# A change to a kernel

A Trainium2 kernel in raw Bass. Each change is traced through the code before it is run; then its result is given, and at the end why.

## The inputs

The reference program's inputs, by name, type and shape:

~~~text
L0_attn_inputs: float32 [16, 512, 128]
L0_attn_Wq: float32 [128, 128]
L0_attn_bq: float32 [128]
L0_ffn_phi_w: float32 [2048, 128]
L0_ffn_phi_b: float32 [2048]
L0_ffn_expert_w: float32 [64, 128, 128]
L0_ffn_expert_b: float32 [64, 128]
L1_attn_W_in: float32 [128, 128]
L1_attn_W_ig: float32 [128, 128]
L1_attn_b_ig: float32 [128]
L1_attn_W_rg: float32 [128, 128]
L1_attn_b_rg: float32 [128]
L1_attn_lam: float32 [128]
L1_attn_W_out: float32 [128, 128]
L1_attn_h0: float32 [1, 1, 128]
L1_attn_norm_w: float32 [128]
L1_ffn_W_r: float32 [128, 128]
L1_ffn_W_k: float32 [128, 128]
L1_ffn_W_v: float32 [128, 128]
L1_ffn_mu_r: float32 [128]
L1_ffn_mu_k: float32 [128]
~~~

## The kernel

This version passes the check below. Parts that the changes do not touch are left out, as marked.

~~~python
from contextlib import ExitStack
import concourse.bass as bass
import concourse.mybir as mybir
import numpy as np
F32 = mybir.dt.float32
F32R = mybir.dt.float32r
BF16 = mybir.dt.bfloat16
ALU = mybir.AluOpType
ACT = mybir.ActivationFunctionType
AX_X = mybir.AxisListType.X
P = 128
TILE = 128
BANK = 512
PE, ACTE, DVE, POOL, SP = "tensor", "scalar", "vector", "gpsimd", "sync"
V_BQ, V_BIG, V_BRG, V_LAM, V_H0, V_NORM, V_MUR, V_MUK = range(8)
W_Q, W_IN, W_IG, W_RG, W_OUT, W_R, W_K, W_V = range(8)
class Stage:
    def __init__(self, sem, producer, inc=1, credit=0):
        self.sem, self.producer, self.inc, self.credit = sem, producer, inc, credit
    def after(self, unit):
        return (unit + 1) * self.inc + self.credit
class Steps:
    def __init__(self, engine, name):
        self.engine, self.name = engine, name
    def __call__(self, who, make, waits=(), done=None):
        if who != self.name:
            return
        for stage, unit in waits:
            value = stage.after(unit)
            if isinstance(value, int) and value <= stage.credit:
                continue
            self.engine.wait_ge(stage.sem, value)
        instruction = make(self.engine)
        if done is not None:
            instruction.then_inc(done.sem, done.inc)
def build(nc, t):
    TOK = t["x"].shape[0]
    NT = TOK // TILE
    SLOTS = t["phiT"].shape[1]
    NEXP = t["expert_b"].shape[0]
    NP = SLOTS // NEXP
    HALVES = 2
    HS = SLOTS // HALVES
    HN = NEXP // HALVES
    SEQ = 512
    NB = TOK // SEQ
    TPB = SEQ // TILE
    CH = SLOTS // P
    EPC = P // NP
    G = 2 * NP
    assert HN == NP == 32 and HS == 2 * BANK and SEQ == BANK
    root = ExitStack()
    def sb(stack, name, shape, dt=F32):
        return stack.enter_context(nc.sbuf_tensor(name, shape, dt))
    def psum(stack, name, shape, dt=F32):
        return stack.enter_context(nc.psum_tensor(name, shape, dt))
    def stage(name, producer, inc=1, credit=0):
        return Stage(root.enter_context(nc.semaphore(name)), producer, inc, credit)
    def phase(program, stages=()):
        with nc.Block() as block:
            for name, part in ((SP, block.sync), (PE, block.tensor), (ACTE, block.scalar), (DVE, block.vector),
                               (POOL, block.gpsimd)):
                def engine_part(engine, name=name):
                    for s in stages:
                        if s.credit and s.producer == name:
                            engine.sem_inc(s.sem, s.credit)
                    program(Steps(engine, name), engine)
                part(engine_part)
    with root:
        XT = sb(root, "xn_transposed", [P, NT, 2, TILE], F32R)
        PHI = sb(root, "phi_transposed", [P, 2, SLOTS], F32R)
        LSE = sb(root, "lse_over_experts", [3 * NP, TOK], BF16)
        YHI = sb(root, "expert_out_high", [P, CH, P], F32R)
        YLO = sb(root, "expert_out_low", [P, CH, P], F32R)
        WRAW = sb(root, "weights", [P, 8, P])
        WHI = sb(root, "weights_high", [P, 4, P], F32R)
        WLO = sb(root, "weights_low", [P, 4, P], F32R)
        VEC = sb(root, "vectors", [P, 8])
        VX = sb(root, "derived_vectors", [P, 8])
        PHIB = sb(root, "phi_bias_by_slot", [P, CH])
        IDENT = sb(root, "identity", [P, P])
        IDENTB = sb(root, "identity_bf16", [P, P], BF16)
        MEAN = sb(root, "ones_over_width", [P, P])
        MINUS_P = sb(root, "minus_slot_pick", [3 * NP, P], BF16)
        EPS = sb(root, "epsilons", [P, 4])
        def hi_f32(ap):
            return ap.bitcast(F32)
        XND = nc.dram_tensor("xn_rows", (TOK, P), F32).ap()
        xnd = XND.rearrange("(n p) d -> p n d", p=P)
        both = ExitStack()
        SM = sb(both, "slot_max", [P, HALVES, NT, NP])
        SS = sb(both, "slot_sum", [P, HALVES, NT, NP])
        XTT = sb(both, "x_tilde", [P, SLOTS])
        front = ExitStack()
        BIAS3 = sb(front, "phi_bias_parts", [3, SLOTS], BF16)
        ONES3 = sb(front, "ones3", [3, TILE], BF16)
        S1M = sb(front, "shift_experts", [G, HS], F32R)
        S2M = sb(front, "shift_experts_to_slots", [G, HS], F32R)
        with ExitStack() as ph:
            XN = [SM[:, :, :, :].rearrange("q h t p -> q (h t p)").rearrange("q (n d) -> q n d", d=P),
                  SS[:, :, :, :].rearrange("q h t p -> q (h t p)").rearrange("q (n d) -> q n d", d=P)]
            xn = lambda k: XN[k // (NT // 2)][:, k % (NT // 2), :]
            phi_raw = XTT
            brow = sb(ph, "bias_row", [1, SLOTS])
            bpart = sb(ph, "bias_part", [1, 3, SLOTS], BF16)
            shifts = [sb(ph, f"shift_raw{k}", [G, HS]) for k in range(2)]
            stats = sb(ph, "stats", [P, NT, 6])
            mv = sb(ph, "mean_var", [P, NT, 2])
            std = sb(ph, "std", [P, NT])
            rstd = sb(ph, "rstd", [P, NT])
            lam2 = sb(ph, "lam_work", [P, 8])
            tp = [psum(ph, f"tp{k}", [P, BANK]) for k in range(2)]
            s_x = [stage(f"p0_x{k}", SP, 16) for k in range(4)]
            s_w = stage("p0_weights", SP, 16)
            s_b = stage("p0_bias", SP, 16)
            s_b3 = stage("p0_bias_parts", SP, 16)
            s_phi = stage("p0_phi", SP, 16)
            s_xnd = stage("p0_xn_stored", SP, 16)
            s_id = stage("p0_identity", POOL)
            s_dve = stage("p0_vector", DVE)
            s_std = stage("p0_std", ACTE)
            s_bn = stage("p0_stats", DVE)
            s_nrm = stage("p0_normalised", DVE)
            s_tp = stage("p0_transposed", PE)
            s_hi = stage("p0_high", ACTE)
            s_lo = stage("p0_low", DVE)
            s_lam = stage("p0_lam", ACTE)
            QX = NT // 4
            def phase0(op, eng):
                for k in range(4):
                    op(SP, lambda e, k=k: e.dma_start(
                        XN[k // 2][:, k % 2 * QX:(k % 2 + 1) * QX, :],
                        t["x"].rearrange("(n p) d -> p n d", p=P)[:, k * QX:(k + 1) * QX, :]), done=s_x[k])
                op(ACTE, lambda e: e.dma_start(phi_raw[:, :], t["phiT"]), done=s_phi)
                op(ACTE, lambda e: e.dma_start(brow[:, :], t["phi_b"]), done=s_b)
                op(ACTE, lambda e: e.dma_start(WRAW[:, :, :], t["weights"]), done=s_w)
                op(ACTE, lambda e: e.dma_start(VEC[:, :], t["vectors"]), done=s_w)
                op(ACTE, lambda e: e.dma_start(PHIB[:, :], t["phi_b_cols"]), done=s_w)
                made = [0]
                def pattern(dst, fill, step):
                    op(POOL, lambda e: e.affine_select(out=dst, in_=dst, compare_op=ALU.not_equal, fill=fill,
                                                       base=0, pattern=step, channel_multiplier=1),
                       [(s_id, made[0] - 1)], s_id)
                    made[0] += 1
                for dst in (IDENT, IDENTB, *shifts, MINUS_P):
                    op(POOL, lambda e, dst=dst: e.memset(dst[:, :], 0.0), done=s_id)
                    made[0] += 1
                pattern(IDENT[:, :], 1.0, [[-1, P]])
                pattern(IDENTB[:, :], 1.0, [[-1, P]])
                for m, rows, fill, step in ((shifts[0], 0, -1.0, [[-1, HN], [0, NP]]),
                                            (shifts[1], 0, 1.0, [[-1, HN], [0, NP]]),
                                            (shifts[1], HN, -1.0, [[0, HN], [-1, NP]])):
                    pattern(m[rows:rows + 32, :].rearrange("r (n p) -> r n p", p=NP), fill, step)
                for part in range(3):
                    pattern(MINUS_P[part * NP:(part + 1) * NP, :].rearrange("r (j p) -> r j p", p=NP),
                            -1.0, [[0, EPC], [-1, NP]])
                n = [0]
                def vec(make, waits=(), chain=True):
                    op(DVE, make, list(waits) + ([(s_dve, n[0] - 1)] if chain and n[0] else []), s_dve)
                    n[0] += 1
                vec(lambda e: e.memset(MEAN[:, :], 1.0 / P), chain=False)
                vec(lambda e: e.memset(ONES3[:, :], 1.0), chain=False)
                vec(lambda e: e.memset(EPS[:, 0:1], 1e-5), chain=False)
                vec(lambda e: e.memset(EPS[:, 1:2], 1e-6), chain=False)
                vec(lambda e: e.memset(EPS[:, 2:3], 1e-8), chain=False)
                vec(lambda e: e.memset(EPS[:, 3:4], 0.0), chain=False)
                eps_ready = n[0] - 1
                for k in range(NT):
                    op(DVE, lambda e, k=k: e.bn_stats(stats[:, k, :], xn(k)), [(s_x[k // QX], 0)], s_bn)
                for k in range(NT):
                    op(DVE, lambda e, k=k: e.bn_aggr(mv[:, k, :], stats[:, k, :]), [(s_bn, k)], s_bn)
                op(ACTE, lambda e: e.activation(std[:, :], mv[:, :, 1], ACT.Sqrt, bias=EPS[:, 0:1]),
                   [(s_bn, 2 * NT - 1), (s_dve, eps_ready)], s_std)
                vec(lambda e: e.reciprocal(rstd[:, :], std[:, :]), [(s_std, 0)], chain=False)
                rstd_ready = n[0] - 1
                def group(g):
                    for j in range(TPB):
                        k = g * TPB + j
                        op(DVE, lambda e, k=k: e.tensor_scalar(
                            xn(k), xn(k), mv[:, k, 0:1], rstd[:, k:k + 1],
                            ALU.subtract, ALU.mult), [(s_dve, rstd_ready)], s_nrm)
                    for j in range(TPB):
                        k = g * TPB + j
                        op(PE, lambda e, k=k, j=j: e.transpose(
                            tp[g % 2][:, j * TILE:(j + 1) * TILE], xn(k), IDENT[:, :]),
                           [(s_nrm, k), (s_id, 5), (s_lo, g - 2)], s_tp)
                    view = tp[g % 2][:, :].rearrange("p (n k) -> p n k", k=TILE)
                    tiles = slice(g * TPB, (g + 1) * TPB)
                    op(ACTE, lambda e: e.activation(XT[:, tiles, 0, :], view, ACT.Copy),
                       [(s_tp, (g + 1) * TPB - 1)], s_hi)
                    op(DVE, lambda e: e.tensor_tensor(XT[:, tiles, 1, :], view, hi_f32(XT[:, tiles, 0, :]),
                                                      ALU.subtract), [(s_hi, g)], s_lo)
                for g in range(NB):
                    group(g)
                for k in range(4):
                    op(SP, lambda e, k=k: e.dma_start(
                        xnd[:, k * QX:(k + 1) * QX, :], XN[k // 2][:, k % 2 * QX:(k % 2 + 1) * QX, :]),
                       [(s_nrm, (k + 1) * QX - 1)], s_xnd)
                for raw, dst in zip(shifts, (S1M, S2M)):
                    vec(lambda e, raw=raw, dst=dst: e.tensor_copy(dst[:, :], raw[:, :]), [(s_id, made[0] - 1)])
                vec(lambda e: e.tensor_copy(PHI[:, 0, :], phi_raw[:, :]), [(s_phi, 0)])
                vec(lambda e: e.tensor_tensor(PHI[:, 1, :], phi_raw[:, :], hi_f32(PHI[:, 0, :]), ALU.subtract))
                vec(lambda e: e.tensor_copy(WHI[:, :, :], WRAW[:, 0:4, :]), [(s_w, 2)])
                vec(lambda e: e.tensor_tensor(WLO[:, :, :], WRAW[:, 0:4, :], hi_f32(WHI[:, :, :]), ALU.subtract))
                vec(lambda e: e.tensor_copy(bpart[:, 0, :], brow[:, :]), [(s_b, 0)])
                vec(lambda e: e.tensor_tensor(brow[:, :], brow[:, :], bpart[:, 0, :], ALU.subtract))
                vec(lambda e: e.tensor_copy(bpart[:, 1, :], brow[:, :]))
                vec(lambda e: e.tensor_tensor(bpart[:, 2, :], brow[:, :], bpart[:, 1, :], ALU.subtract))
                bias_ready = n[0] - 1
                for part in range(3):
                    op(SP, lambda e, part=part: e.dma_start(BIAS3[part:part + 1, :], bpart[:, part, :]),
                       [(s_dve, bias_ready)], s_b3)
                vec(lambda e: e.tensor_scalar(WRAW[:, W_OUT, :], WRAW[:, W_OUT, :], VEC[:, V_NORM:V_NORM + 1], None,
                                              ALU.mult))
                vec(lambda e: e.tensor_scalar(VX[:, 0:1], VEC[:, V_BIG:V_BIG + 1], 0.5, None, ALU.mult))
                vec(lambda e: e.tensor_scalar(VX[:, 1:2], VEC[:, V_BRG:V_BRG + 1], 0.5, None, ALU.mult))
                vec(lambda e: e.tensor_scalar(VX[:, 3:5], VEC[:, V_MUR:V_MUK + 1], -1.0, 1.0, ALU.mult, ALU.add))
                op(ACTE, lambda e: e.activation(lam2[:, 0:1], VEC[:, V_LAM:V_LAM + 1], ACT.Exp, scale=-1.0),
                   [(s_w, 2)], s_lam)
                vec(lambda e: e.tensor_scalar(lam2[:, 1:2], lam2[:, 0:1], 1.0, None, ALU.add), [(s_lam, 0)])
                vec(lambda e: e.reciprocal(lam2[:, 2:3], lam2[:, 1:2]))
                vec(lambda e: e.tensor_scalar(lam2[:, 4:5], lam2[:, 2:3], 1e-8, None, ALU.add))
                lam_ready = n[0] - 1
                op(ACTE, lambda e: e.activation(lam2[:, 3:4], lam2[:, 4:5], ACT.Ln), [(s_dve, lam_ready)], s_lam)
                vec(lambda e: e.tensor_scalar(VX[:, 2:3], lam2[:, 3:4], 4.0, None, ALU.mult), [(s_lam, 1)])
                op(SP, lambda e: e.nop(), [(s_b3, 2), (s_xnd, 3)])
            phase(phase0)
        with ExitStack() as ph:
            xs = [sb(ph, f"xs{b}", [P, 2, TILE], F32R) for b in range(2)]
            xns = [sb(ph, f"xns{b}", [P, P]) for b in range(2)]
            mx = [sb(ph, f"mx{b}", [P, G]) for b in range(2)]
            mr = [sb(ph, f"mr{b}", [P, G], F32R) for b in range(2)]
            mt = [sb(ph, f"mt{b}", [G, TILE], F32R) for b in range(2)]
            ed = [sb(ph, f"ed{b}", [P, HS]) for b in range(2)]
            ec = [sb(ph, f"ec{b}", [P, HS]) for b in range(2)]
# ... lines 236 to 238 left out
            rz = [sb(ph, f"rz{b}", [P, HN]) for b in range(2)]
            lg = [psum(ph, f"lg{b}", [P, HS]) for b in range(2)]
            acc = [psum(ph, f"acc{k}", [P, BANK]) for k in range(2)]
            tr = [psum(ph, f"tr{b}", [G, TILE]) for b in range(2)]
            s_xs = [stage(f"p1_xs{b}", SP, 16) for b in range(2)]
            s_xns = [stage(f"p1_xns{b}", SP, 16) for b in range(2)]
            s_l = [stage(f"p1_logits{k}", PE) for k in range(2)]
            s_mx = stage("p1_max", DVE)
# ... lines 247 to 251 left out
            s_s2 = [stage(f"p1_shift2{k}", PE) for k in range(2)]
            s_ec = [stage(f"p1_exp_slots{k}", ACTE) for k in range(2)]
            s_zd = stage("p1_expert_sum", DVE)
            s_rz = stage("p1_expert_sum_inverse", DVE)
            s_cs = stage("p1_slot_half_sum", POOL)
            s_sm = stage("p1_slot_shift_kept", ACTE)
            s_dd = [stage(f"p1_dispatch{k}", POOL) for k in range(2)]
            s_ss = stage("p1_slot_sum", DVE)
            s_xa = [stage(f"p1_x_tilde{k}", PE) for k in range(2)]
            s_ev = stage("p1_x_tilde_copied", ACTE)
            def by_parity(s, u, b):
                class Halved:
                    sem, credit = s[b].sem, 0
                    after = staticmethod(lambda _: (u - b) // 2 * 16 + 16 if isinstance(u, int)
                                         else (u - b) * 8 + 16)
                return (Halved, 0)
            def slot(op, h, u, v, first, last, u_ok=True, v_ok=True, w_ok=True, xs_ok=True):
                a = h * NT + u
                b, c = v, 1 - v
                half = h * HS
                if xs_ok:
                    op(SP, lambda e: e.dma_start(hi_f32(xs[c][:, :, :]), hi_f32(
                        XT[:, bass.ds(u + 1, 1), :, :].rearrange("q o a k -> q (o a) k"))),
                       [(s_l[1], a - 1)], s_xs[c])
                if v_ok:
                    op(SP, lambda e: e.dma_start(xns[c][:, :], XND[bass.ds((u - 1) * TILE, TILE), :]),
                       [(s_xa[1], a - 3)], s_xns[c])
                def logits(k):
                    cols = slice(half + k * BANK, half + (k + 1) * BANK)
                    out = lg[b][:, k * BANK:(k + 1) * BANK]
                    op(PE, lambda e: e.matmul(out, ONES3[:, :], BIAS3[:, cols], start=True, stop=False),
                       [(s_ec[k], a - 2)])
                    op(PE, lambda e: e.matmul(out, xs[b][:, 0, :], PHI[:, 0, cols], start=False, stop=False),
                       [by_parity(s_xs, a, b)])
                    op(PE, lambda e: e.matmul(out, xs[b][:, 0, :], PHI[:, 1, cols], start=False, stop=False))
                    op(PE, lambda e: e.matmul(out, xs[b][:, 1, :], PHI[:, 0, cols], start=False, stop=True),
                       done=s_l[k])
                def shift(k, matrix, waits, done):
                    cols = slice(k * BANK, (k + 1) * BANK)
                    op(PE, lambda e: e.matmul(lg[c][:, cols], mt[c][:, :], matrix[:, cols], start=False, stop=True,
                                              skip_group_check=True), waits, done)
                def x_tilde(k):
                    cols = slice(k * BANK, (k + 1) * BANK)
                    op(PE, lambda e: e.matmul(acc[k][:, :], xns[b][:, :], dd[b][:, cols], start=first, stop=last,
                                              skip_group_check=True),
                       [by_parity(s_xns, a - 2, b), (s_dd[k], a - 2)] + ([(s_ev, 2 * h - 1)] if first else []),
                       s_xa[k])
                if u_ok:
                    logits(0)
                if v_ok:
                    op(PE, lambda e: e.matmul(tr[c][:, :], hi_f32(mr[c][:, :]), IDENT[:, :], start=True, stop=True),
                       [(s_mm, a - 1), (s_mt, a - 3)], s_tr)
                if u_ok:
# ... lines 305 to 315 left out
                if v_ok:
                    op(ACTE, lambda e: e.activation(mt[c][:, :], tr[c][:, :], ACT.Copy),
                       [(s_tr, a - 1), (s_s2[1], a - 3)], s_mt)
                    for k in range(2):
                        cols = slice(k * BANK, (k + 1) * BANK)
                        op(ACTE, lambda e, k=k, cols=cols: e.activation(ed[c][:, cols], lg[c][:, cols], ACT.Exp),
                           [(s_s1[k], a - 1), (s_dd[k], a - 3), (s_zd, a - 3)], s_ed[k])
                    for k in range(2):
# ... lines 324 to 332 left out
                def bank_max(k):
                    op(DVE, lambda e: e.tensor_reduce(
                        mx[b][:, k * HN // 2:(k + 1) * HN // 2],
                        lg[b][:, k * BANK:(k + 1) * BANK].rearrange("q (n p) -> q n p", p=NP), AX_X, ALU.max),
                       [(s_l[k], a), (s_mm, a - 2)], s_mx)
# ... lines 338 to 382 left out
        with ExitStack() as ph:
# ... lines 384 to 389 left out
            EG = 8
# ... lines 391 to 407 left out
                def vec(make, waits=()):
                    op(DVE, make, waits, s_v)
                    nv[0] += 1
                    return (s_v, nv[0] - 1)
                def act(make, waits=()):
                    op(ACTE, make, waits, s_a)
                    na[0] += 1
                    return (s_a, na[0] - 1)
                def pe(make, waits=()):
                    op(PE, make, waits, s_p)
                    npe[0] += 1
                    return (s_p, npe[0] - 1)
                def load_experts(g):
                    op(SP, lambda e: e.dma_start(ew[g % 2][:, :, :], t["expert_w"][:, g * EG:(g + 1) * EG, :]),
                       [ys[(g - 1) * EG // EPC - 1]] if g >= 2 else (), s_ewg[g % 2])
# ... lines 423 to 501 left out
        with ExitStack() as ph:
            RC = 2
# ... lines 504 to 509 left out
            B = {n: sb(ph, "b_" + n, [P, SEQ]) for n in names}
            XP = sb(ph, "xn1", [P, SEQ + 1])
            R = {n: sb(ph, "r_" + n, [P, SEQ], F32R) for n in ("qh", "ql", "vh", "vl", "xh", "xl")}
# ... lines 513 to 516 left out
            yac = psum(ph, "yac", [P, SEQ])
            at = [psum(ph, f"at{k}", [P, SEQ]) for k in range(2)]
            lp = [psum(ph, f"lp{k}", [P, SEQ]) for k in range(3)]
            c_l = stage("c_logits", PE)
            c_e = stage("c_exp", ACTE)
# ... lines 522 to 525 left out
            def once(name, producer, inc=1, credit=1):
                s = stage(name, producer, inc, credit)
                side.append(s)
                return s
            y_c = once("y_copied", ACTE)
            ALL = dict(
                q_p=PE, q_f=ACTE, q_h=DVE, q_l=DVE, v_p=PE, v_h=ACTE, v_l=DVE,
                o_c=ACTE,
                xr_dma=SP, out_dma=SP,
                t_y=ACTE, u_y=DVE, us=POOL, res=DVE, mn=PE, xc=DVE, sq=ACTE, vr=PE, ln=ACTE, rs=ACTE, xn=DVE,
                xh=DVE, xl=DVE, p_r=PE, p_i=PE, p_x=PE, t_r=ACTE, t_i=ACTE, a=ACTE, ix=DVE, a2=ACTE, om=DVE,
                sl=ACTE, sr=ACTE, gt=DVE, hh=DVE, hq=ACTE, hm=PE, hl=ACTE, hr=ACTE, po=PE, o1=DVE,
                wr=POOL, wk=POOL, xr=DVE, xk=DVE, pr=PE, pk=PE, tr2=ACTE, kr=ACTE, ka=ACTE, pv=PE, f1=DVE,
                tf=ACTE, f2=DVE, f3=DVE, f4=DVE)
            FOUR = dict(s=PE, m=DVE, n=DVE, x=ACTE, z=DVE, p=DVE, w=PE, k=PE, kh=ACTE, kl=DVE)
            S4 = {n: stage("a_" + n, who) for n, who in FOUR.items()}
            S = {n: once("b_" + n, who, credit=16 if who == SP else 1, inc=16 if who == SP else 1)
                 for n, who in ALL.items()}
            def tiles_of(i, part):
                return XT[:, bass.ds(i * TPB, TPB), part, :]
            def chunk_logits(op, i, c):
                g = i * CH + c
                cols = slice(c * P, (c + 1) * P)
                out = lgp[c % 2][:, :]
                op(PE, lambda e: e.matmul(out, MINUS_P[:, :], LSE[:, bass.ds(i * SEQ, SEQ)], start=True, stop=False),
                   [(c_e, g - 2)])
                op(PE, lambda e: e.matmul(out, PHI[:, 0, cols], tiles_of(i, 0), start=False, stop=False))
                op(PE, lambda e: e.matmul(out, PHI[:, 0, cols], tiles_of(i, 1), start=False, stop=False))
                op(PE, lambda e: e.matmul(out, PHI[:, 1, cols], tiles_of(i, 0), start=False, stop=True), done=c_l)
                op(ACTE, lambda e: e.activation(cf[c % 2][:, :], out, ACT.Exp, bias=PHIB[:, c:c + 1]),
                   [(c_l, g), (c_s, g - 2)], c_e)
                op(DVE, lambda e: e.tensor_copy(chi[c % RC][:, :], cf[c % 2][:, :]),
                   [(c_e, g), (c_y, g - RC)], c_h)
                op(DVE, lambda e: e.tensor_tensor(clo[c % RC][:, :], cf[c % 2][:, :], hi_f32(chi[c % RC][:, :]),
                                                  ALU.subtract), [(c_h, g)], c_s)
            def chunk_y(op, i, c):
                g = i * CH + c
                op(PE, lambda e: e.matmul(yac[:, :], YHI[:, c, :], chi[c % RC][:, :], start=c == 0, stop=False),
                   [(c_h, g)] + ([(y_c, i - 1)] if c == 0 else []))
                op(PE, lambda e: e.matmul(yac[:, :], YLO[:, c, :], chi[c % RC][:, :], start=False, stop=False))
                op(PE, lambda e: e.matmul(yac[:, :], YHI[:, c, :], clo[c % RC][:, :], start=False, stop=c == CH - 1),
                   [(c_s, g)], c_y)
            def three(op, out, w, hi, lo, waits, done):
                op(PE, lambda e: e.matmul(out, WHI[:, w, :], hi(), start=True, stop=False), waits)
                op(PE, lambda e: e.matmul(out, WHI[:, w, :], lo(), start=False, stop=False))
                op(PE, lambda e: e.matmul(out, WLO[:, w, :], hi(), start=False, stop=True), done=done)
            def attention(op, i):
                j = lambda n, back=0: (S[n], i - back)
                q = lambda n, k, back=0: (S4[n], (i - back) * TPB + k)
                scale = float(P) ** -0.5
                def project():
                    three(op, at[0][:, :], W_Q, lambda: tiles_of(i, 0), lambda: tiles_of(i, 1), [j("o_c", 1)], S["q_p"])
                    op(ACTE, lambda e: e.activation(B["qf"][:, :], at[0][:, :], ACT.Identity,
                                                    bias=VEC[:, V_BQ:V_BQ + 1]), [j("q_p"), j("v_p", 1)], S["q_f"])
                    op(DVE, lambda e: e.tensor_copy(R["qh"][:, :], B["qf"][:, :]), [j("q_f"), q("s", TPB-1, 1)], S["q_h"])
                    op(DVE, lambda e: e.tensor_tensor(R["ql"][:, :], B["qf"][:, :], hi_f32(R["qh"][:, :]),
                                                      ALU.subtract), [j("q_h")], S["q_l"])
                def values():
                    for k in range(TPB):
                        cols = slice(k * TILE, (k + 1) * TILE)
                        op(PE, lambda e, cols=cols: e.transpose(at[1][:, cols], B["qf"][:, cols], IDENT[:, :]),
                           [j("q_f"), q("kl", TPB-1, 1)] if k == 0 else (), S["v_p"] if k == TPB - 1 else None)
                    op(ACTE, lambda e: e.activation(R["vh"][:, :], at[1][:, :], ACT.Copy), [j("v_p"), q("w", TPB-1, 1)], S["v_h"])
                    op(DVE, lambda e: e.tensor_tensor(R["vl"][:, :], at[1][:, :], hi_f32(R["vh"][:, :]), ALU.subtract),
                       [j("v_h")], S["v_l"])
                def scores(r):
                    rows = slice(r * TILE, (r + 1) * TILE)
                    bank = at[r % 2][:, :]
                    free = [j("q_f"), j("v_l"), q("x", 0), q("x", 1)]
# ... lines 595 to 600 left out
                    E = B[f"e{r}"][:, :]
# ... lines 602 to 608 left out
                def turn(k):
                    keys = slice(k * TILE, (k + 1) * TILE)
                    for r in range(TPB):
                        op(PE, lambda e, r=r: e.transpose(at[1][:, r * TILE:(r + 1) * TILE], B[f"e{r}"][:, keys],
                                                          IDENT[:, :]),
                           [q("p", r)] + ([q("x", 3) if k == 0 else q("kl", k - 1)] if r == 0 else []),
                           S4["k"] if r == TPB - 1 else None)
                    op(ACTE, lambda e: e.activation(pth[k % 2][:, :], at[1][:, :], ACT.Copy),
                       [q("k", k), q("w", k-2) if k >= 2 else q("w", k+2, 1)], S4["kh"])
                    op(DVE, lambda e: e.tensor_tensor(ptl[k % 2][:, :], at[1][:, :], hi_f32(pth[k % 2][:, :]),
                                                      ALU.subtract), [q("kh", k)], S4["kl"])
                def weigh(k):
                    keys = slice(k * TILE, (k + 1) * TILE)
                    for n, (v, pt_, after) in enumerate(((R["vh"], pth, "kh"), (R["vl"], pth, "kh"),
                                                         (R["vh"], ptl, "kl"))):
                        op(PE, lambda e, v=v, pt_=pt_, n=n: e.matmul(
                            at[0][:, :], v[:, keys], pt_[k % 2][:, :], start=k == 0 and n == 0,
                            stop=k == TPB - 1 and n == 2),
                           [q(after, k)] + ([j("v_l"), q("x", 2)] if k == 0 and n == 0 else []),
                           S4["w"] if n == 2 else None)
                def finish():
                    op(ACTE, lambda e: e.activation(B["st"][:, :], at[0][:, :], ACT.Copy),
                       [q("w", TPB-1), (S["us"], i - 1)], S["o_c"])
                def group(*pieces):
                    return lambda: [piece() for piece in pieces]
                return [project, values, lambda: scores(0), lambda: scores(1), lambda: scores(2), lambda: scores(3),
# ... lines 635 to 637 left out
            def layer1(op, i):
# ... lines 639 to 641 left out
                x_prev = XP[:, 0:SEQ]
                def tt(who, out, a, b, f, waits, done):
                    op(who, lambda e: e.tensor_tensor(out[:, :], a[:, :], b[:, :], f), waits, S[done])
                def af(out, in_, func, waits, done, **kw):
                    op(ACTE, lambda e: e.activation(out[:, :], in_[:, :], func, **kw), waits, S[done])
                def residual():
                    op(SP, lambda e: e.dma_start(B["xraw"][:, :], t["xT"][:, bass.ds(i * SEQ, SEQ)]),
                       [j("res", 1)], S["xr_dma"])
                    op(DVE, lambda e: e.scalar_tensor_tensor(B["x1"][:, :], B["ty"][:, :], 0.5, B["xraw"][:, :],
                                                             ALU.mult, ALU.add),
                       [j("us"), j("xr_dma"), j("f4", 1)], S["res"])
                def norm_mean():
                    op(PE, lambda e: e.matmul(lp[0][:, :], MEAN[:, :], B["x1"][:, :], start=True, stop=True),
                       [j("res"), j("f1", 1), j("o1", 1)], S["mn"])
                    tt(DVE, B["xc"], B["x1"], lp[0], ALU.subtract, [j("mn")], "xc")
                    af(B["sq"], B["xc"], ACT.Square, [j("xc")], "sq")
                def norm_var():
                    op(PE, lambda e: e.matmul(lp[1][:, :], MEAN[:, :], B["sq"][:, :], start=True, stop=True),
                       [j("sq"), j("o1", 1), j("hl", 1)], S["vr"])
                    af(B["rs"], lp[1], ACT.Ln, [j("vr")], "ln", bias=one(EPS, 0))
                    af(B["rs"], B["rs"], ACT.Exp, [j("ln")], "rs", scale=-0.5)
                    op(DVE, lambda e: e.tensor_tensor(x_in, B["xc"][:, :], B["rs"][:, :], ALU.mult),
                       [j("rs"), j("wk", 1)], S["xn"])
                    op(DVE, lambda e: e.tensor_copy(R["xh"][:, :], x_in), [j("xn"), j("p_x", 1)], S["xh"])
                    op(DVE, lambda e: e.tensor_tensor(R["xl"][:, :], x_in, hi_f32(R["xh"][:, :]), ALU.subtract),
                       [j("xh")], S["xl"])
# ... lines 668 to 680 left out
                def mix():
                    for n, k, dst in ((0, V_MUR, "wr"), (1, V_MUK, "wk")):
                        op(POOL, lambda e, n=n: e.tensor_tensor(
                            B["xr" if n == 0 else "xk"][:, :], x_prev, one(VX, 3 + n).broadcast_to([P, SEQ]),
                            ALU.mult),
                           [j("xn"), (S["xr" if n == 0 else "xk"], i - 1)], S[dst])
                    for n, k, src, dst, fin in ((0, V_MUR, "xr", "xr", "pr"), (1, V_MUK, "xk", "xk", "pk")):
                        op(DVE, lambda e, k=k, src=src, dst=dst: e.scalar_tensor_tensor(
                            B[dst][:, :], x_in, one(VEC, k), B[src][:, :], ALU.mult, ALU.add),
                           [j("wr" if n == 0 else "wk"), (S[fin], i - 1)], S[dst])
                def ffn_in():
                    op(PE, lambda e: e.matmul(lp[0][:, :], WRAW[:, W_R, :], B["xr"][:, :], start=True, stop=True),
                       [j("xr"), j("t_i")], S["pr"])
                    af(B["f1"], lp[0], ACT.Tanh, [j("pr"), j("f4", 1)], "tr2", scale=0.5)
                    op(PE, lambda e: e.matmul(lp[2][:, :], WRAW[:, W_K, :], B["xk"][:, :], start=True, stop=True),
                       [j("xk"), j("t_r")], S["pk"])
                    af(B["kr"], lp[2], ACT.Relu, [j("pk")], "kr")
                    af(B["kr"], B["kr"], ACT.Square, [j("kr"), j("pv", 1)], "ka")
                def ffn_out():
                    op(PE, lambda e: e.matmul(lp[0][:, :], WRAW[:, W_V, :], B["kr"][:, :], start=True, stop=True),
                       [j("ka"), j("tr2")], S["pv"])
                    op(DVE, lambda e: e.scalar_tensor_tensor(B["kr"][:, :], B["f1"][:, :], 1.0, lp[0][:, :],
                                                             ALU.add, ALU.mult), [j("pv"), j("ka")], S["f1"])
                    af(B["xr"], B["kr"], ACT.Tanh, [j("f1"), j("pr")], "tf", scale=0.25)
                    op(DVE, lambda e: e.scalar_tensor_tensor(B["f1"][:, :], B["xr"][:, :], 1.0, B["kr"][:, :],
                                                             ALU.add, ALU.mult), [j("tf")], S["f2"])
                def silu_y():
                    af(B["ty"], yt, ACT.Tanh, [(y_c, i), j("res", 1)], "t_y", scale=0.5)
                    op(DVE, lambda e: e.scalar_tensor_tensor(B["ty"][:, :], B["ty"][:, :], 1.0, yt[:, :],
                                                             ALU.add, ALU.mult), [j("t_y")], S["u_y"])
                    tt(POOL, B["ty"], B["ty"], B["st"], ALU.mult, [j("u_y"), (S["o_c"], i)], "us")
                def recur():
                    af(B["a2"], B["a2"], ACT.Ln, [j("om")], "sl", bias=one(EPS, 1))
                    af(B["a2"], B["a2"], ACT.Exp, [j("sl")], "sr", scale=0.5)
                    op(DVE, lambda e: e.scalar_tensor_tensor(B["ti"][:, :], B["ti"][:, :], 0.5, B["a2"][:, :],
                                                             ALU.mult, ALU.mult), [j("sr"), j("ix")], S["gt"])
                    op(DVE, lambda e: e.tensor_tensor_scan(B["hh"][:, :], B["aa"][:, :], B["ti"][:, :],
                                                           one(VEC, V_H0), ALU.mult, ALU.add),
                       [j("gt"), j("a"), j("po", 1)], S["hh"])
                    af(B["sq"], B["hh"], ACT.Square, [j("hh"), j("vr")], "hq")
# ... lines 721 to 737 left out
            def table(op, name):
                op(ACTE, lambda e: e.preload_act_table_set(name))
            def y_copy(op, i):
                op(ACTE, lambda e: e.activation(yt[:, :], yac[:, :], ACT.Copy),
                   [(c_y, i * CH + CH - 1), (S["u_y"], i - 1)], y_c)
            def iteration(op, i, main=True, first=True, second=True):
                pieces = {c: [] for c in range(CH)}
                if main:
# ... lines 746 to 759 left out
                for c in range(CH):
                    if main:
                        chunk_logits(op, i, c)
                    if c >= 2 and main:
                        chunk_y(op, i, c - 2)
                    elif c < 2 and first:
                        chunk_y(op, i - 1, CH - 2 + c)
                        if c == 1:
                            y_copy(op, i - 1)
                    for piece in pieces[c]:
                        piece()
            def phase2(op, eng):
                op(DVE, lambda e: e.memset(XP[:, 0:1], 0.0), done=s_zero)
                op(POOL, lambda e: e.nop(), [(s_zero, 0)])
                iteration(op, 0, first=False, second=False)
                iteration(op, 1, second=False)
                with eng.Fori(2, NB) as i:
                    iteration(op, i)
                iteration(op, NB, main=False)
                iteration(op, NB + 1, main=False, first=False)
                op(SP, lambda e: e.nop(), [(S["out_dma"], NB - 1)])
            s_zero = stage("zero_column", DVE)
            phase(phase2, side)
def kernel(**inputs):
# ... lines 784 to 787 left out
    tokens, d = x.shape[0] * x.shape[1], x.shape[2]
    x = x.reshape(tokens, d)
    vectors = [a["L0_attn_bq"], a["L1_attn_b_ig"], a["L1_attn_b_rg"], a["L1_attn_lam"],
               a["L1_attn_h0"].reshape(-1), a["L1_attn_norm_w"], a["L1_ffn_mu_r"], a["L1_ffn_mu_k"]]
    weights = [a["L0_attn_Wq"], a["L1_attn_W_in"].T, a["L1_attn_W_ig"].T, a["L1_attn_W_rg"].T,
               a["L1_attn_W_out"].T, a["L1_ffn_W_r"].T, a["L1_ffn_W_k"].T, a["L1_ffn_W_v"].T]
    arrays = {
        "x": x,
        "xT": x.T,
        "phiT": a["L0_ffn_phi_w"].T,
        "phi_b": a["L0_ffn_phi_b"].reshape(1, -1),
        "phi_b_cols": a["L0_ffn_phi_b"].reshape(-1, P).T,
        "expert_w": a["L0_ffn_expert_w"].transpose(1, 0, 2),
        "expert_b": a["L0_ffn_expert_b"],
        "weights": np.stack(weights, axis=1),
        "vectors": np.stack(vectors, axis=1),
    }
    nc = bacc.Bacc("TRN2", target_bir_lowering=False, num_devices=1)
    feed, t = {}, {}
    for name, value in arrays.items():
        value = np.ascontiguousarray(value)
        feed[f"in_{name}"] = value
        t[name] = nc.dram_tensor(f"in_{name}", value.shape, mybir.dt.from_np(value.dtype), kind="ExternalInput").ap()
    t["out"] = nc.dram_tensor("out_t", (d, tokens), F32, kind="ExternalOutput").ap()
    build(nc, t)
    r = run_bass_kernel_spmd(nc, [feed], core_ids=[0])
    out = r.results[0]["out_t"]
    return np.ascontiguousarray(out.T).reshape(inputs["L0_attn_inputs"].shape)
~~~

## The check

Each version is built for the chip and then run in the instruction-level simulator with its race detector on. The run must end, and the outputs must be finite and agree with the reference within bounds. A version can fail by a data race, a semaphore race, a deadlock, NaN or inf, wrong values, a read of memory that it has not written, or a refusal by the build. The simulator fills memory that was never written with NaN and refuses most reads of bytes that still belong to an earlier tile.

## Change 1, to the kernel above

~~~diff
--- before.py
+++ after.py
@@ -77,12 +77,11 @@
         WLO = sb(root, "weights_low", [P, 4, P], F32R)
         VEC = sb(root, "vectors", [P, 8])
         VX = sb(root, "derived_vectors", [P, 8])
-        PHIB = sb(root, "phi_bias_by_slot", [P, CH])
         IDENT = sb(root, "identity", [P, P])
         IDENTB = sb(root, "identity_bf16", [P, P], BF16)
         MEAN = sb(root, "ones_over_width", [P, P])
         MINUS_P = sb(root, "minus_slot_pick", [3 * NP, P], BF16)
-        EPS = sb(root, "epsilons", [P, 4])
+        EPS = sb(root, "epsilons", [P, 5])
         def hi_f32(ap):
             return ap.bitcast(F32)
         XND = nc.dram_tensor("xn_rows", (TOK, P), F32).ap()
@@ -92,8 +91,6 @@
         SS = sb(both, "slot_sum", [P, HALVES, NT, NP])
         XTT = sb(both, "x_tilde", [P, SLOTS])
         front = ExitStack()
-        BIAS3 = sb(front, "phi_bias_parts", [3, SLOTS], BF16)
-        ONES3 = sb(front, "ones3", [3, TILE], BF16)
         S1M = sb(front, "shift_experts", [G, HS], F32R)
         S2M = sb(front, "shift_experts_to_slots", [G, HS], F32R)
         with ExitStack() as ph:
@@ -102,25 +99,32 @@
             xn = lambda k: XN[k // (NT // 2)][:, k % (NT // 2), :]
             phi_raw = XTT
             brow = sb(ph, "bias_row", [1, SLOTS])
-            bpart = sb(ph, "bias_part", [1, 3, SLOTS], BF16)
+            bone = sb(ph, "bias_factor", [1, P])
             shifts = [sb(ph, f"shift_raw{k}", [G, HS]) for k in range(2)]
             stats = sb(ph, "stats", [P, NT, 6])
             mv = sb(ph, "mean_var", [P, NT, 2])
             std = sb(ph, "std", [P, NT])
             rstd = sb(ph, "rstd", [P, NT])
+            nmr = sb(ph, "minus_mean_rstd", [P, NT])
             lam2 = sb(ph, "lam_work", [P, 8])
             tp = [psum(ph, f"tp{k}", [P, BANK]) for k in range(2)]
+            pc = [psum(ph, f"phi_mean{k}", [P, BANK]) for k in range(4)]
+            wc = psum(ph, "wq_mean", [P, P])
             s_x = [stage(f"p0_x{k}", SP, 16) for k in range(4)]
             s_w = stage("p0_weights", SP, 16)
             s_b = stage("p0_bias", SP, 16)
-            s_b3 = stage("p0_bias_parts", SP, 16)
+            s_pc = stage("p0_phi_mean", PE)
+            s_ps = stage("p0_phi_shifted", DVE)
+            s_ph = stage("p0_phi_high", ACTE)
+            s_pl = stage("p0_phi_low", POOL)
             s_phi = stage("p0_phi", SP, 16)
             s_xnd = stage("p0_xn_stored", SP, 16)
             s_id = stage("p0_identity", POOL)
             s_dve = stage("p0_vector", DVE)
             s_std = stage("p0_std", ACTE)
             s_bn = stage("p0_stats", DVE)
-            s_nrm = stage("p0_normalised", DVE)
+            s_nrm = stage("p0_normalised_vector", DVE)
+            s_nra = stage("p0_normalised_scalar", ACTE)
             s_tp = stage("p0_transposed", PE)
             s_hi = stage("p0_high", ACTE)
             s_lo = stage("p0_low", DVE)
@@ -135,7 +139,6 @@
                 op(ACTE, lambda e: e.dma_start(brow[:, :], t["phi_b"]), done=s_b)
                 op(ACTE, lambda e: e.dma_start(WRAW[:, :, :], t["weights"]), done=s_w)
                 op(ACTE, lambda e: e.dma_start(VEC[:, :], t["vectors"]), done=s_w)
-                op(ACTE, lambda e: e.dma_start(PHIB[:, :], t["phi_b_cols"]), done=s_w)
                 made = [0]
                 def pattern(dst, fill, step):
                     op(POOL, lambda e: e.affine_select(out=dst, in_=dst, compare_op=ALU.not_equal, fill=fill,
@@ -159,71 +162,108 @@
                     op(DVE, make, list(waits) + ([(s_dve, n[0] - 1)] if chain and n[0] else []), s_dve)
                     n[0] += 1
                 vec(lambda e: e.memset(MEAN[:, :], 1.0 / P), chain=False)
-                vec(lambda e: e.memset(ONES3[:, :], 1.0), chain=False)
+                vec(lambda e: e.memset(bone[:, :], -1.0 / P), chain=False)
                 vec(lambda e: e.memset(EPS[:, 0:1], 1e-5), chain=False)
                 vec(lambda e: e.memset(EPS[:, 1:2], 1e-6), chain=False)
                 vec(lambda e: e.memset(EPS[:, 2:3], 1e-8), chain=False)
                 vec(lambda e: e.memset(EPS[:, 3:4], 0.0), chain=False)
+                vec(lambda e: e.memset(EPS[:, 4:5], 1.0), chain=False)
                 eps_ready = n[0] - 1
-                for k in range(NT):
-                    op(DVE, lambda e, k=k: e.bn_stats(stats[:, k, :], xn(k)), [(s_x[k // QX], 0)], s_bn)
-                for k in range(NT):
-                    op(DVE, lambda e, k=k: e.bn_aggr(mv[:, k, :], stats[:, k, :]), [(s_bn, k)], s_bn)
-                op(ACTE, lambda e: e.activation(std[:, :], mv[:, :, 1], ACT.Sqrt, bias=EPS[:, 0:1]),
-                   [(s_bn, 2 * NT - 1), (s_dve, eps_ready)], s_std)
-                vec(lambda e: e.reciprocal(rstd[:, :], std[:, :]), [(s_std, 0)], chain=False)
-                rstd_ready = n[0] - 1
-                def group(g):
-                    for j in range(TPB):
+                rstd_ready = [0] * 4
+                def part(q):
+                    return slice(q * QX, (q + 1) * QX)
+                def statistics(q):
+                    base = 2 * QX * q
+                    for k in range(QX):
+                        op(DVE, lambda e, k=k: e.bn_stats(stats[:, q * QX + k, :], xn(q * QX + k)), [(s_x[q], 0)], s_bn)
+                    for k in range(QX):
+                        op(DVE, lambda e, k=k: e.bn_aggr(mv[:, q * QX + k, :], stats[:, q * QX + k, :]),
+                           [(s_bn, base + k)], s_bn)
+                    op(ACTE, lambda e: e.activation(std[:, part(q)], mv[:, part(q), 1], ACT.Sqrt, bias=EPS[:, 0:1]),
+                       [(s_bn, base + 2 * QX - 1), (s_dve, eps_ready)], s_std)
+                def inverse(q):
+                    vec(lambda e: e.reciprocal(rstd[:, part(q)], std[:, part(q)]), [(s_std, q)], chain=False)
+                    vec(lambda e: e.scalar_tensor_tensor(nmr[:, part(q)], mv[:, part(q), 0], -1.0, rstd[:, part(q)],
+                                                         ALU.mult, ALU.mult))
+                    rstd_ready[q] = n[0] - 1
+                def normalise(g):
+                    ready = [(s_dve, rstd_ready[g // 4])]
+                    for j in range(2):
                         k = g * TPB + j
                         op(DVE, lambda e, k=k: e.tensor_scalar(
-                            xn(k), xn(k), mv[:, k, 0:1], rstd[:, k:k + 1],
-                            ALU.subtract, ALU.mult), [(s_dve, rstd_ready)], s_nrm)
+                            xn(k), xn(k), mv[:, k, 0:1], rstd[:, k:k + 1], ALU.subtract, ALU.mult), ready, s_nrm)
+                        k = g * TPB + 2 + j
+                        op(ACTE, lambda e, k=k: e.activation(
+                            xn(k), xn(k), ACT.Identity, bias=nmr[:, k:k + 1], scale=rstd[:, k:k + 1]), ready, s_nra)
                     for j in range(TPB):
                         k = g * TPB + j
                         op(PE, lambda e, k=k, j=j: e.transpose(
                             tp[g % 2][:, j * TILE:(j + 1) * TILE], xn(k), IDENT[:, :]),
-                           [(s_nrm, k), (s_id, 5), (s_lo, g - 2)], s_tp)
+                           [(s_nrm if j < 2 else s_nra, 2 * g + j % 2), (s_id, 5), (s_lo, g - 2)], s_tp)
+                def split(g):
                     view = tp[g % 2][:, :].rearrange("p (n k) -> p n k", k=TILE)
                     tiles = slice(g * TPB, (g + 1) * TPB)
-                    op(ACTE, lambda e: e.activation(XT[:, tiles, 0, :], view, ACT.Copy),
+                    op(ACTE, lambda e: e.activation(XT[:, tiles, 0, :], view, ACT.Identity, bias=EPS[:, 4:5]),
                        [(s_tp, (g + 1) * TPB - 1)], s_hi)
-                    op(DVE, lambda e: e.tensor_tensor(XT[:, tiles, 1, :], view, hi_f32(XT[:, tiles, 0, :]),
-                                                      ALU.subtract), [(s_hi, g)], s_lo)
-                for g in range(NB):
-                    group(g)
+                    op(DVE, lambda e: e.scalar_tensor_tensor(XT[:, tiles, 1, :], view, 1.0, hi_f32(XT[:, tiles, 0, :]),
+                                                             ALU.add, ALU.subtract), [(s_hi, g)], s_lo)
+                for k in range(4):
+                    cols = slice(k * BANK, (k + 1) * BANK)
+                    op(PE, lambda e, k=k, cols=cols: e.matmul(pc[k][:, :], MEAN[:, :], phi_raw[:, cols],
+                                                              start=True, stop=False), [(s_phi, 0), (s_dve, 1)])
+                    op(PE, lambda e, k=k, cols=cols: e.matmul(pc[k][:, :], bone[:, :], brow[:, cols],
+                                                              start=False, stop=True), [(s_b, 0)], s_pc)
+                op(PE, lambda e: e.matmul(wc[:, :], MEAN[:, :], WRAW[:, W_Q, :], start=True, stop=True),
+                   [(s_w, 1)], s_pc)
+                def shift_phi():
+                    for k in range(4):
+                        cols = slice(k * BANK, (k + 1) * BANK)
+                        op(DVE, lambda e, k=k, cols=cols: e.tensor_tensor(
+                            phi_raw[:, cols], phi_raw[:, cols], pc[k][:, :], ALU.subtract), [(s_pc, k)], s_ps)
+                        op(ACTE, lambda e, cols=cols: e.activation(PHI[:, 0, cols], phi_raw[:, cols], ACT.Copy),
+                           [(s_ps, k)], s_ph)
+                        op(POOL, lambda e, cols=cols: e.tensor_tensor(
+                            PHI[:, 1, cols], phi_raw[:, cols], hi_f32(PHI[:, 0, cols]), ALU.subtract),
+                           [(s_ph, k), (s_id, made[0] - 1)], s_pl)
+                    op(DVE, lambda e: e.tensor_tensor(WRAW[:, W_Q, :], WRAW[:, W_Q, :], wc[:, :], ALU.subtract),
+                       [(s_pc, 4)], s_ps)
+                    op(ACTE, lambda e: e.activation(WHI[:, :, :], WRAW[:, 0:4, :], ACT.Copy), [(s_ps, 4)], s_ph)
+                    op(POOL, lambda e: e.tensor_tensor(WLO[:, :, :], WRAW[:, 0:4, :], hi_f32(WHI[:, :, :]),
+                                                       ALU.subtract), [(s_ph, 4)], s_pl)
+                statistics(0)
+                statistics(1)
+                inverse(0)
+                for g in range(NB + 1):
+                    if g == 2:
+                        shift_phi()
+                    if g % 4 == 2 and g < 8:
+                        statistics(g // 4 + 2)
+                    if g % 4 == 3 and g < 12:
+                        inverse(g // 4 + 1)
+                    if g < NB:
+                        normalise(g)
+                    if g > 0:
+                        split(g - 1)
                 for k in range(4):
                     op(SP, lambda e, k=k: e.dma_start(
                         xnd[:, k * QX:(k + 1) * QX, :], XN[k // 2][:, k % 2 * QX:(k % 2 + 1) * QX, :]),
-                       [(s_nrm, (k + 1) * QX - 1)], s_xnd)
+                       [(s_nrm, (k + 1) * QX // 2 - 1), (s_nra, (k + 1) * QX // 2 - 1)], s_xnd)
                 for raw, dst in zip(shifts, (S1M, S2M)):
                     vec(lambda e, raw=raw, dst=dst: e.tensor_copy(dst[:, :], raw[:, :]), [(s_id, made[0] - 1)])
-                vec(lambda e: e.tensor_copy(PHI[:, 0, :], phi_raw[:, :]), [(s_phi, 0)])
-                vec(lambda e: e.tensor_tensor(PHI[:, 1, :], phi_raw[:, :], hi_f32(PHI[:, 0, :]), ALU.subtract))
-                vec(lambda e: e.tensor_copy(WHI[:, :, :], WRAW[:, 0:4, :]), [(s_w, 2)])
-                vec(lambda e: e.tensor_tensor(WLO[:, :, :], WRAW[:, 0:4, :], hi_f32(WHI[:, :, :]), ALU.subtract))
-                vec(lambda e: e.tensor_copy(bpart[:, 0, :], brow[:, :]), [(s_b, 0)])
-                vec(lambda e: e.tensor_tensor(brow[:, :], brow[:, :], bpart[:, 0, :], ALU.subtract))
-                vec(lambda e: e.tensor_copy(bpart[:, 1, :], brow[:, :]))
-                vec(lambda e: e.tensor_tensor(bpart[:, 2, :], brow[:, :], bpart[:, 1, :], ALU.subtract))
-                bias_ready = n[0] - 1
-                for part in range(3):
-                    op(SP, lambda e, part=part: e.dma_start(BIAS3[part:part + 1, :], bpart[:, part, :]),
-                       [(s_dve, bias_ready)], s_b3)
                 vec(lambda e: e.tensor_scalar(WRAW[:, W_OUT, :], WRAW[:, W_OUT, :], VEC[:, V_NORM:V_NORM + 1], None,
-                                              ALU.mult))
+                                              ALU.mult), [(s_w, 1)])
                 vec(lambda e: e.tensor_scalar(VX[:, 0:1], VEC[:, V_BIG:V_BIG + 1], 0.5, None, ALU.mult))
                 vec(lambda e: e.tensor_scalar(VX[:, 1:2], VEC[:, V_BRG:V_BRG + 1], 0.5, None, ALU.mult))
                 vec(lambda e: e.tensor_scalar(VX[:, 3:5], VEC[:, V_MUR:V_MUK + 1], -1.0, 1.0, ALU.mult, ALU.add))
                 op(ACTE, lambda e: e.activation(lam2[:, 0:1], VEC[:, V_LAM:V_LAM + 1], ACT.Exp, scale=-1.0),
-                   [(s_w, 2)], s_lam)
+                   [(s_w, 1)], s_lam)
                 vec(lambda e: e.tensor_scalar(lam2[:, 1:2], lam2[:, 0:1], 1.0, None, ALU.add), [(s_lam, 0)])
                 vec(lambda e: e.reciprocal(lam2[:, 2:3], lam2[:, 1:2]))
                 vec(lambda e: e.tensor_scalar(lam2[:, 4:5], lam2[:, 2:3], 1e-8, None, ALU.add))
                 lam_ready = n[0] - 1
                 op(ACTE, lambda e: e.activation(lam2[:, 3:4], lam2[:, 4:5], ACT.Ln), [(s_dve, lam_ready)], s_lam)
                 vec(lambda e: e.tensor_scalar(VX[:, 2:3], lam2[:, 3:4], 4.0, None, ALU.mult), [(s_lam, 1)])
-                op(SP, lambda e: e.nop(), [(s_b3, 2), (s_xnd, 3)])
+                op(SP, lambda e: e.nop(), [(s_xnd, 3)])
             phase(phase0)
         with ExitStack() as ph:
             xs = [sb(ph, f"xs{b}", [P, 2, TILE], F32R) for b in range(2)]
@@ -279,10 +319,8 @@
                 def logits(k):
                     cols = slice(half + k * BANK, half + (k + 1) * BANK)
                     out = lg[b][:, k * BANK:(k + 1) * BANK]
-                    op(PE, lambda e: e.matmul(out, ONES3[:, :], BIAS3[:, cols], start=True, stop=False),
-                       [(s_ec[k], a - 2)])
-                    op(PE, lambda e: e.matmul(out, xs[b][:, 0, :], PHI[:, 0, cols], start=False, stop=False),
-                       [by_parity(s_xs, a, b)])
+                    op(PE, lambda e: e.matmul(out, xs[b][:, 0, :], PHI[:, 0, cols], start=True, stop=False),
+                       [by_parity(s_xs, a, b), (s_ec[k], a - 2)])
                     op(PE, lambda e: e.matmul(out, xs[b][:, 0, :], PHI[:, 1, cols], start=False, stop=False))
                     op(PE, lambda e: e.matmul(out, xs[b][:, 1, :], PHI[:, 0, cols], start=False, stop=True),
                        done=s_l[k])
@@ -552,7 +590,7 @@
                 op(PE, lambda e: e.matmul(out, PHI[:, 0, cols], tiles_of(i, 0), start=False, stop=False))
                 op(PE, lambda e: e.matmul(out, PHI[:, 0, cols], tiles_of(i, 1), start=False, stop=False))
                 op(PE, lambda e: e.matmul(out, PHI[:, 1, cols], tiles_of(i, 0), start=False, stop=True), done=c_l)
-                op(ACTE, lambda e: e.activation(cf[c % 2][:, :], out, ACT.Exp, bias=PHIB[:, c:c + 1]),
+                op(ACTE, lambda e: e.activation(cf[c % 2][:, :], out, ACT.Exp),
                    [(c_l, g), (c_s, g - 2)], c_e)
                 op(DVE, lambda e: e.tensor_copy(chi[c % RC][:, :], cf[c % 2][:, :]),
                    [(c_e, g), (c_y, g - RC)], c_h)
@@ -796,7 +834,6 @@
         "xT": x.T,
         "phiT": a["L0_ffn_phi_w"].T,
         "phi_b": a["L0_ffn_phi_b"].reshape(1, -1),
-        "phi_b_cols": a["L0_ffn_phi_b"].reshape(-1, P).T,
         "expert_w": a["L0_ffn_expert_w"].transpose(1, 0, 2),
         "expert_b": a["L0_ffn_expert_b"],
         "weights": np.stack(weights, axis=1),
~~~

### Trace

1. Hunks in order.
- Root buffers: `PHIB` is removed and `EPS` goes from 4 to 5 columns.
- Front buffers: `BIAS3` and `ONES3` are removed.
- Phase 0 buffers: `bpart` is removed; `bone` [1,128] and `nmr` are added. PSUM gains `pc[0..3]` (one bank each) and `wc` [128,128].
- Semaphores: `s_b3` is removed; `s_pc`, `s_ps`, `s_ph`, `s_pl` and `s_nra` are added.
- DMAs: the `PHIB` load, which incremented `s_w`, is removed.
- Phase 0 body: statistics run per quarter, normalising is shared between DVE and ACT, `XT` holds xn+1, `PHI` and W_Q are shifted, and PHI/WHI/WLO splitting moves to ACT and POOL.
- Phase 1 `logits`: the bias matmul is removed and its wait joins the next matmul.
- Phase 2: the Exp bias is removed. Host: `phi_b_cols` is removed.

2. Algebra. `pc` = MEANᵀ·phi + boneᵀ·brow = mean(phi) − b/128. DVE makes phi' = phi − mean + b/128, so the sum of phi' over the width is b. With `XT` = xn+1, the logit is xn·phi' + b. The rows of xn sum to zero up to rounding, so xn·phi' = xn·phi. The result is xn·phi + b, which replaces both the bf16 bias matmul and the `PHIB` bias. For W_Q, subtracting `wc` gives columns of sum zero, so (xn+1)·W' = xn·W and `bias=VEC[:, V_BQ...]` remains valid. `x_tilde` reads `XND`, stored from `xn(k)` without the +1, which is what it read before. The low half is (view+1)−hi, the same sum as ACT's, so hi+lo keeps about fp32 accuracy. Does `scores` read `XT`? Its lines are left out. The printed projection, values and layer 1 reach `XT` only through `three`, and `three` on W_Q is corrected.

3. Sizes. `pc` needs 4·512 = 2048 = SLOTS, and HS = 1024 with two halves confirms it. `rstd_ready[g // 4]` treats 4 groups of 4 tiles as a quarter, so it needs QX = 16, NT = 64, NB = 16. Is TOK = 8192? The line giving it is not printed. If so, `g // 4` is exactly the quarter. The remaining hand runs use NT = 64.

4. Memset count on `s_dve`: MEAN is 0, bone 1, EPS columns 2 to 6, so `eps_ready` = 6. The `pc` matmul waits `(s_dve, 1)`, value 2, which covers MEAN and bone because DVE is a strict FIFO. `EPS[:, 4:5]` is read by ACT in `split`, after ACT's first Sqrt waited for value 7. Each new constant is written before its first read.

5. Statistics. For q=0, `base` is 0: bn_stats give counts 1..16, and bn_aggr k waits value k+1, its own input. Sqrt waits `2*QX-1` = 31, value 32. For q=1, base is 32 and Sqrt waits value 64; for q=3 it waits 128. `s_std` index q matches the call order 0,1,2,3. In `inverse`, the reciprocal waits `(s_std, q)`, and the `nmr` instruction chains on the reciprocal's `s_dve`. Its `mv` read is a DVE read after a DVE write, which the Trainium skill on VectorE warns is unsafe without a semaphore. Here bn_aggr → `s_bn` → Sqrt → `s_std` → reciprocal orders it.

6. Quarter schedule. statistics(2) is at g=2 and statistics(3) at g=6; inverse(1), (2), (3) are at g=3, 7, 11. The first users are normalise(4), (8) and (12). `rstd_ready` is filled identically on every engine because `vec` increments `n[0]` outside `op`.

7. Normalise counts. For g=0, DVE does tiles 0,1 (`s_nrm` 1,2) and ACT tiles 2,3 (`s_nra` 1,2). The transposes wait index `2*g + j % 2`: j=0,1 on `s_nrm` and j=2,3 on `s_nra`, again indices 0,1. For g=15 the indices are 30,31, final value 32. Could ACT overwrite tile 2 before bn_stats read it? ACT waits `rstd_ready[0]`, which follows the whole quarter's bn_stats, themselves after `s_x[0]`. That orders both the DMA write and the DVE read. Stores: k=0 waits index 7 on both semaphores, which is groups 0..3, 16 tiles; k=3 waits index 31 on both. The counts agree.

8. `tp` banks. Group g writes `tp[g%2]` after `(s_lo, g-2)`. For g=2 this is value 1, raised by split(0), which ran in iteration 1. ACT reads the bank, then DVE waits `(s_hi, g)`, so the two reads never share the bank at once. At g=16 only split(15) runs. Banks come to 2+4+1 = 7 of 8.

9. PHI shift. PE waits `(s_phi, 0)`, then `(s_b, 0)`, and raises `s_pc` on the closing matmul. DVE overwrites `phi_raw[:, cols]` in place after `(s_pc, k)`, so after PE read those columns. ACT waits `(s_ps, k)`. POOL waits `(s_ph, k)` and writes SBUF only, so the PSUM ban does not touch it. Each DVE instruction takes one PSUM input. The four starts hit four different banks, so no `first_mm` clears another group. The wait on `(s_id, made[0]-1)` also separates POOL from its own earlier patterns.

10. Weights. Two DMAs now feed `s_w`; `(s_w, 1)` is 32, the full sum, so partial completions cannot satisfy it. `wc` is index 4 of `s_pc`, and DVE's W_Q write is index 4 of `s_ps`. WHI and WLO read WRAW 0:4, while the later in-place scale touches W_OUT = 4, outside the slice. ACT's read of slices 1..3 follows the load through PE and DVE. The W_OUT scale and the lam Exp wait `(s_w, 1)`, covering VEC.

11. Deadlock by queue order. PE's five early products wait only for DMAs and memsets. ACT's first two Sqrts need only DVE statistics and the EPS memsets; DVE's inverse(0) needs only the first Sqrt. In iteration 1, DVE and ACT issue normalise(1) before split(0), which needs group 0 transposes whose producers were issued in iteration 0. In iteration 2 `shift_phi` needs only `s_pc` and, on POOL, `s_id` from its own earlier patterns, and then runs DVE → ACT → POOL with nothing coming back. PE's group g waits on split(g-2), issued earlier. There is no cycle.

12. Names and tail. `def part(q)` rebinds the earlier loop variable `part`, but the MINUS_P loop is over and the BIAS3 loop is gone. `s_pl` has no waiter: is POOL's last write of PHI and WLO seen by phase 1? The next reader is in another `nc.Block()`. The last `VX[:, 2:3]` write has no waiter either, so both rest on the block's end joining the engines. The printed lines do not show that mechanism, which leaves a small risk. The SP nop still waits for `s_xnd` 3, which protects the DRAM reads.

13. Phase 1 logits. The first matmul has start=True and carries both `by_parity(s_xs, a, b)` and `(s_ec[k], a - 2)`, so the bank is not cleared before Exp read it. `shift` with start=False still finds its bits set. In phase 2, `chunk_logits` still opens with MINUS_P. Printed readers of BIAS3, ONES3 and PHIB are all gone; left-out lines are not judged. SBUF shrinks.

14. POOL writes fp32r low halves. The Trainium skill does not say whether this is restricted; the inputs and output are ordinary 4-byte SBUF operands. ACT with [P,1] scale and bias is within what ACTIVATE accepts.

15. Weighing: no fault is found. The riskiest access is the in-place `phi_raw` overwrite, closed by `(s_pc, k)`; next is POOL's unwaited final write, which relies on the block boundary. The remaining doubts are left-out uses of `XT` and the token count. The forecast is a pass.

Verdict before the run: it passes the check (chance of passing: 83 in 100).

### Result

The version passed the check.

## Why change 1 passed

A near version failed with a data race:

~~~text
RaceCondition: Serialization hazard (Pool instruction with Q7 core 0 reading SBUF partitions 64-79 then Pool instruction with Q7 core 4 reading SBUF partitions 64-79): the earlier instruction is Pool instruction #18 and engine Pool is only synchronized with Pool instructions through #17 when the current instruction issues; two Q7 cores both reading, or both writing, the same 16 SBUF partitions at the same time can corrupt data and hang the Pool engine (seen on trn2 hardware). Make the Pool engine wait for the earlier instruction's completion before it issues the current one.
Earlier instruction:
[cut]
~~~

From that version to this one:

~~~diff
--- before.py
+++ after.py
@@ -225,5 +225,5 @@
                         op(POOL, lambda e, cols=cols: e.tensor_tensor(
                             PHI[:, 1, cols], phi_raw[:, cols], hi_f32(PHI[:, 0, cols]), ALU.subtract),
-                           [(s_ph, k)], s_pl)
+                           [(s_ph, k), (s_id, made[0] - 1)], s_pl)
                     op(DVE, lambda e: e.tensor_tensor(WRAW[:, W_Q, :], WRAW[:, W_Q, :], wc[:, :], ALU.subtract),
                        [(s_pc, 4)], s_ps)
~~~

The version holds because `[(s_ph, k), (s_id, made[0] - 1)], s_pl)` puts two waits before POOL's PHI subtraction. Five memsets and eight patterns make `made[0]` 13, so the second wait is for value 13, the completion of the last pattern.

That pattern is the third of `MINUS_P[part * NP:(part + 1) * NP, :]`, on partitions 64 to 95. Q7 cores are counted from the operand's start partition, so its core 0 reads 64-79. The PHI `tensor_tensor` starts at partition 0, so its core 4 reads 64-79.

The near version had only `(s_ph, k)`, which follows DVE and ACT work and says nothing about the last pattern. Each pattern waits for its predecessor, and none waits for the last. The message's "Q7 core 0" then "Q7 core 4", both "reading SBUF partitions 64-79", fits this pair; the instruction text for #18 is cut, but this is the only Pool pattern or memset before the PHI subtraction that starts at partition 64, and the added wait for its completion is the only line that differs. The buffers differ, yet the cores still clash on the same 16 partitions. The rule comes from the message. The Trainium skill on GPSIMD adds that consecutive Pool instructions are no barrier between cores.

Later POOL subtractions, `WLO` included, all start at partition 0, so their core maps agree.

On a chip. No chip run of this version is shown, and a pass in the simulator leaves that open.

The trace in hindsight. Step 9 touched the deciding line: the wait "also separates POOL from its own earlier patterns". That is true, since it waits for value 13, but it names neither the start partitions 64 and 0 nor the cores, so the hazard was closed without its reason. Step 15 ranks other accesses as the riskiest. The counts hold: `eps_ready` 6, Sqrt values 32 to 128, store index 7 to 31, seven PSUM banks, `s_w` 32. Step 3 assumed the token count, step 2 left `scores` open, step 12 rested on the block's end, and step 14 left fp32r on POOL open; the pass settles these for the checker only.

To carry over. When a change adds a Pool compute instruction after Pool instructions whose operands start at another partition, work out which core serves each 16 partitions and check that it waits for the last earlier one, even where the buffers differ.
